# A change to a kernel

A Trainium2 kernel in Tile. Each change is traced through the code before it is run; then its result is given, and at the end why.

## The inputs

From the reference program:

~~~python
kernel_name = 'mk_gnn_ffn_d1_gnn_r8_7ced3d'
~~~

The reference program's inputs, by name, type and shape:

~~~text
x: float32 [12500, 256]
src: int32 [200000]
dst: int32 [200000]
L0_gnn_W1: float32 [256, 256]
L0_gnn_b1: float32 [256]
L0_gnn_W2: float32 [256, 256]
L0_gnn_b2: float32 [256]
L0_gnn_W3: float32 [256, 256]
L0_gnn_b3: float32 [256]
L0_ffn_attention_mask: float32 [8, 1, 1, 512]
L0_ffn_wr: float32 [256, 1]
L0_ffn_br: float32 [1]
L0_ffn_w1: float32 [256, 1024]
L0_ffn_b1: float32 [1024]
L0_ffn_w2: float32 [1024, 256]
L0_ffn_b2: float32 [256]
~~~

## The kernel

This version passes the check below. Parts that the changes do not touch are left out, as marked.

~~~python
import math
from contextlib import ExitStack
import concourse.bass as bass
import concourse.tile as tile
from concourse import mybir
from concourse._compat import with_exitstack
from concourse.bass import ds
F32 = mybir.dt.float32
BF16 = mybir.dt.bfloat16
I32 = mybir.dt.int32
AF = mybir.ActivationFunctionType
OP = mybir.AluOpType
AX = mybir.AxisListType
DVE = mybir.EngineType.DVE
P = 128
N = 12500
D = 256
E = 200000
H = 4 * D
NB = (N + P - 1) // P
TAIL = N - (NB - 1) * P
GT = 4
GE = GT * P
NT = (E + P - 1) // P
NG = (NT + GT - 1) // GT
TC = (NT + P - 1) // P
UG = (E + NB * (GE - 1)) // GE
UT = UG * GT
# ... lines 29 to 40 left out
WB = 4
NP = 4
HOT = NP * WB
PASSES = (3, NP, 2)
# ... lines 45 to 53 left out
    return int((E * p - 5 * math.sqrt(E * p * (1 - p))) // GE)
def groups_done(blocks):
    p = math.sqrt(min(blocks * P / N, 1.0))
    return min(NG, -int(-(E * p + 5 * math.sqrt(E * p * (1 - p))) // GE))
def pairs(b0):
    b = b0
    while b < NB:
        n = 1 if b + 2 >= NB and TAIL < P else min(2, NB - b)
# ... lines 62 to 68 stand in the diff
    ctx: ExitStack,
    tc: tile.TileContext,
    x: bass.AP,
    src: bass.AP,
    dst: bass.AP,
    gw1: bass.AP,
    gb1: bass.AP,
    gw2: bass.AP,
    gb2: bass.AP,
    gw3: bass.AP,
    gb3: bass.AP,
    wr: bass.AP,
    br: bass.AP,
    w1: bass.AP,
    b1: bass.AP,
    w2: bass.AP,
    b2: bass.AP,
    out: bass.AP,
):
    nc = tc.nc
    DC = D // P
    HK = H // P
    const = ctx.enter_context(tc.tile_pool(name="const", bufs=1))
    small = ctx.enter_context(tc.tile_pool(name="small", bufs=2))
    dram = ctx.enter_context(tc.tile_pool(name="dram", bufs=1, space=bass.MemoryType.DRAM))
    slots = dram.tile([P * UT, 2], I32, name="slots")
    counts = [dram.tile([NS, P, 2 * WB, HB * U], BF16, name=f"counts{p}") for p in range(NP)]
    owns = [dram.tile([NB * P, D], F32, name=f"own{i}") for i in range(3)]
    ys = dram.tile([NB * P, 2, D], F32, name="ys")
    tables = [dram.tile([NB * P, PARTS * D], BF16, name=f"table{i}") for i in range(3)]
    def rows(v, n):
        return bass.AP(tensor=v.tensor, offset=v.offset, ap=[[0, P], [1, n]])
# ... lines 101 to 112 left out
    before = const.tile([P, P], F32, name="before")
    nc.vector.tensor_scalar(before, col_less, 0.0, None, op0=OP.is_gt)
# ... lines 115 to 123 left out
    graph = of_graph.enter_context(tc.tile_pool(name="graph", bufs=1))
# ... lines 125 to 128 left out
    block_at = graph.tile([1, UG], I32, name="block_at")
    ring_at = graph.tile([1, 2, NG], I32, name="ring_at")
    cnt = graph.tile([P, NB], F32, name="cnt")
    unruly = graph.tile([1, 1], I32, name="unruly")
    bad = const.tile([P, 9], F32, name="bad")
    nc.vector.memset(bad, 0.0)
# ... lines 135 to 143 left out
    nc.vector.tensor_scalar(by_parity[:, :, 1], iota[:, :NB], float(NB), None, op0=OP.add)
# ... lines 145 to 151 left out
    nc.vector.tensor_scalar(odd_at, odd, float(NB), None, op0=OP.mult)
    own_half = graph.tile([P, P], F32, name="own_half")
    nc.vector.tensor_scalar(own_half, iota, float(U), None, op0=OP.is_ge)
# ... lines 155 to 161 left out
    def layer_product(pool, i):
        wt = pool.tile([P, DC, D], F32, name="gw", bufs=1)
# ... lines 164 to 169 left out
    def groups():
        b = 0
        while b < NB:
            n = min(GB, NB - b)
            if b + n == NB and TAIL < P and n > 1:
                n -= 1
            yield b, n
            b += n
# ... lines 178 to 183 left out
    def load_x(to):
        if TAIL < P:
            nc.gpsimd.memset(to[:, NB - 1, :], 0.0)
        for b, n in groups():
            move_rows(nc.sync, x, to[:, b : b + n, :], b, n, False)
    def first_stats(work, of):
# ... lines 190 to 192 left out
        def squares(b, n):
            for j in range(b, b + n):
                dump = work.tile([P, D], F32, name="dump")
                nc.scalar.activation(
                    dump, of[:, j, :], AF.Square, bias=less[:, j : j + 1], accum_out=square[:, j : j + 1]
                )
        last = None
        for b, n in groups():
            for j in range(b, b + n):
                dump = work.tile([P, D], F32, name="dump")
                nc.scalar.activation(dump, of[:, j, :], AF.Identity, accum_out=total[:, j : j + 1])
            nc.scalar.mul(less[:, b : b + n], total[:, b : b + n], -1.0 / D)
            if last is not None:
# ... lines 206 to 213 left out
    def in_lanes(steps):
        lanes = []
        steps = iter(steps)
        while True:
            lanes = [lane for lane in lanes if next(lane, "end") != "end"]
            lane = next(steps, None)
            if lane is not None:
                next(lane)
                lanes.append(lane)
            elif not lanes:
                break
    of_first = ExitStack()
    first_pool = of_first.enter_context(tc.tile_pool(name="first", bufs=2))
# ... lines 227 to 235 left out
    with ExitStack() as s:
        edges = s.enter_context(tc.tile_pool(name="tiles", bufs=1))
        psum = s.enter_context(tc.tile_pool(name="ps_tiles", bufs=2, space=bass.MemoryType.PSUM))
        nc.gpsimd.memset(lo, -1.0)
        of = []
        full = TC * P if E == TC * P * P else (TC - 1) * P
        for k, (v, fill) in enumerate(((dst, -1), (src, 0))):
# ... lines 243 to 246 left out
            more = E // P - full
            if more:
                nc.sync.dma_start(
                    raw[:more, TC - 1, :], v[full * P : (full + more) * P].rearrange("(t e) -> t e", e=P)
                )
            if ER:
                nc.sync.dma_start(
                    raw[more : more + 1, TC - 1, :ER], v[E - ER : E].rearrange("(t e) -> t e", t=1)
# ... lines 255 to 257 left out
            of.append(rawf)
        with nc.allow_non_contiguous_dma(reason="one target of each group"):
            q = NG // (DT // GT)
            nc.sync.dma_start(
                first_of[:q, :],
                bass.AP(tensor=dst.tensor, offset=dst.offset, ap=[[DT * P, q], [GE, DT // GT]]),
            )
            r = NG - q * (DT // GT)
            if r:
                nc.sync.dma_start(
                    first_of[q : q + 1, :r],
                    bass.AP(tensor=dst.tensor, offset=dst.offset + q * DT * P, ap=[[DT * P, 1], [GE, r]]),
# ... lines 270 to 272 left out
        for k, to in ((0, dt), (1, idx)):
            for c in range(0, TC, 4):
                n = min(4, TC - c)
                pt = psum.tile([P, 4, P], F32, name="pt0")
                for j in range(n):
                    nc.tensor.transpose(pt[:, j, :], of[k][:, c + j, :], ident)
# ... lines 279 to 286 left out
        if ER:
            no = edges.tile([P, 1], F32, name="no")
            nc.vector.tensor_scalar(no, dt[:, NT - 1 : NT], 0.0, float(2 * P), op0=OP.min, op1=OP.mult)
            nc.vector.tensor_tensor(lo[:, NT - 1 : NT], li[:, NT - 1 : NT], no, OP.add)
        p0 = psum.tile([P, NG], F32, name="p0")
        nc.tensor.matmul(p0, ones[0:1, :], dt[0:1, 0 : NG * GT : GT], start=True, stop=True)
        g0 = edges.tile([P, NG], I32, name="g0")
        nc.vector.tensor_copy(g0, p0)
        r0 = edges.tile([P, NG], I32, name="r0")
        nc.vector.tensor_scalar(r0, g0, P - 1, None, op0=OP.bitwise_and)
        rf = edges.tile([P, NG], F32, name="rf")
        nc.vector.tensor_copy(rf, r0)
        nc.vector.tensor_scalar(here[:, :NG], rf, pcol, None, op0=OP.is_le)
        nc.vector.tensor_scalar(there[:, :NG], rf, pcol, None, op0=OP.is_gt)
        b0 = edges.tile([1, NG], I32, name="b0")
        nc.vector.tensor_scalar(b0, g0[0:1, :], 7, None, op0=OP.logical_shift_right)
        nc.vector.tensor_scalar(block_at[:, :NG], b0, float(NB - 1), float(D), op0=OP.min, op1=OP.mult)
        b1_ = edges.tile([1, NG], I32, name="b1_")
        nc.vector.tensor_scalar(b1_, b0, 1, None, op0=OP.add)
        for k, v in enumerate((b0, b1_)):
            slot_k = edges.tile([1, NG], I32, name=f"slot{k}")
            nc.vector.tensor_scalar(slot_k, v, R - 1, None, op0=OP.bitwise_and)
            nc.vector.tensor_scalar(ring_at[:, k, :], slot_k, float(D), None, op0=OP.mult)
        far = edges.tile([P, NG, GT], F32, name="far")
        nc.vector.tensor_tensor(
            far, dt[:, : NG * GT].rearrange("p (g t) -> p g t", t=GT),
            p0[:, :, None].to_broadcast([P, NG, GT]), OP.subtract,
        )
        farf = far.rearrange("p g t -> p (g t)")
        nc.vector.scalar_tensor_tensor(farf, farf, -float(P - 1), farf, op0=OP.add, op1=OP.mult)
        if NT < NG * GT:
# ... lines 318 to 320 left out
        nc.vector.tensor_reduce(bad[:, 0:1], farf, AX.X, OP.max)
        least = edges.tile([1, NG], F32, name="least")
        nc.gpsimd.memset(least, -1.0)
        ends = [b + n for b, n in pairs(min(PASSES) * WB)] + [h * WB for h in PASSES]
        for e in sorted(set(ends)):
            if groups_done(e) < NG:
                nc.gpsimd.memset(least[:, groups_done(e) : groups_done(e) + 1], float(e * P))
        nc.vector.tensor_tensor(least, p0[0:1, :], least, OP.is_lt)
        nc.vector.tensor_reduce(bad[0:1, 8:9], least, AX.X, OP.max)
        for k, h in enumerate(sorted(set(PASSES))):
            t = first_group(h * WB) * GT
            nc.vector.tensor_scalar(bad[:, 2 + k : 3 + k], dt[:, t - 1 : t], float(h * WB * P), None, op0=OP.is_ge)
    with ExitStack() as s:
        hot = s.enter_context(tc.tile_pool(name="hot0", bufs=3))
        edges = s.enter_context(tc.tile_pool(name="count", bufs=1))
        ps_c = s.enter_context(tc.tile_pool(name="ps_c", bufs=1, space=bass.MemoryType.PSUM))
# ... lines 337 to 351 left out
        nc.vector.tensor_reduce(
            per, pcnt.rearrange("p w (g t) -> p g w t", t=GT), AX.X, OP.add
# ... lines 354 to 363 left out
        ps_d = s.enter_context(tc.tile_pool(name="ps_d", bufs=1, space=bass.MemoryType.PSUM))
        pdeg = ps_d.tile([P, NB], F32, name="pdeg")
        for g in range(DT // GT):
            for k, op in ((0, OP.is_ge), (1, OP.is_lt)):
# ... lines 368 to 376 left out
    def sort_edges():
        with ExitStack() as s:
            edges = s.enter_context(tc.tile_pool(name="edges", bufs=1))
            hot = s.enter_context(tc.tile_pool(name="hot", bufs=2))
            work = s.enter_context(tc.tile_pool(name="work", bufs=2))
            slot = edges.tile([P, UT, 2], I32, name="slot")
# ... lines 383 to 404 left out
            if ER:
                sent = edges.tile([P, 1], F32, name="sent")
                nc.vector.tensor_scalar(sent, pcol, float(ER), float(2 * NB), op0=OP.is_ge, op1=OP.mult)
                nc.vector.tensor_tensor(hi[:, EC:NCOL], hi[:, EC:NCOL], sent, OP.add)
            nc.gpsimd.memset(slot[:, :, 0], 0)
            nc.gpsimd.memset(slot[:, :, 1], -1)
            nc.sync.dma_start(slots.rearrange("(p u) k -> p (u k)", p=P), slot.rearrange("p u k -> p (u k)"))
            def one_hot(of, c, n, width, name):
                t = hot.tile([P, HC if name != "rank" else RC, width], BF16, name=f"oh_{name}")
                nc.vector.tensor_tensor(
                    t[:, :n, :],
                    of[:, c : c + n, None].to_broadcast([P, n, width]),
# ... lines 417 to 421 left out
            with tc.tile_pool(name="ps_deg", bufs=1, space=bass.MemoryType.PSUM) as psum:
                pdeg = psum.tile([P, NB], F32, name="pdeg2")
# ... lines 424 to 430 left out
                pn = psum.tile([P, 1], F32, name="pn")
                nc.tensor.matmul(pn[:NB], cnt, ones[:, 0:1], start=True, stop=True)
                n_i = edges.tile([P, 1], I32, name="n_i")
                nc.vector.tensor_scalar(n_i[:NB], pn[:NB], float(GE - 1), None, op0=OP.add)
# ... lines 435 to 438 left out
                pb = psum.tile([1, NB], F32, name="pb")
                nc.tensor.matmul(pb, n_t[:NB], before[:NB, :NB], start=True, stop=True)
                nc.vector.tensor_scalar(base, pb, float(GE), None, op0=OP.mult)
                pe = psum.tile([P, 1], F32, name="pe")
# ... lines 443 to 448 left out
                pu = psum.tile([1, UG], F32, name="pu")
                nc.tensor.matmul(pu, ones[:NB, 0:1], past[:NB, :], start=True, stop=True)
                nc.vector.tensor_scalar(block_at, pu, float(NB - 1), float(D), op0=OP.min, op1=OP.mult)
            nc.vector.memset(here, 1.0)
            nc.vector.memset(there, 0.0)
            psum = s.enter_context(tc.tile_pool(name="ps_sort", bufs=2, space=bass.MemoryType.PSUM))
            def rank(c, n, base, pos):
                oh = one_hot(hi, c, n, NB, "rank")
                pr = psum.tile([P, RC + 1, NB], F32, name="pr")
# ... lines 458 to 467 left out
                nc.vector.tensor_reduce(pos, own[:, :n, :], AX.X, OP.add)
                return nxt
            scattered = []
            def scatter(c, n, pos):
# ... lines 472 to 476 left out
                nc.vector.scalar_tensor_tensor(
                    at[:, :n], pi[:, 1, :n], float(UT), pi[:, 2, :n], op0=OP.mult, op1=OP.add
                )
                for j in range(n):
                    m = ER if c + j == EC else P
                    st = nc.gpsimd.indirect_dma_start(
                        out=slots,
                        out_offset=bass.IndirectOffsetOnAxis(ap=at[:m, j : j + 1], axis=0),
# ... lines 485 to 487 left out
                    tc.declare_no_dep(st.ins, group="scatter", reason="each edge has a place of its own")
                    tc.add_to_no_dep_group("scatter", st.ins)
                    scattered.append(st.ins.name)
# ... lines 491 to 497 left out
            ld = nc.sync.dma_start(slot.rearrange("p u k -> p (u k)"), slots.rearrange("(p u) k -> p (u k)", p=P))
            landed = mybir.DependencyInfo(mybir.DependencyClass.Sync, mybir.DependencyReason.DATA)
            for name in scattered:
                tc.add_manual_dep(ld.ins, name, landed, reason="every edge is in its place")
            nc.vector.tensor_copy(idx, slot[:, :, 0])
            nc.vector.tensor_copy(lo, slot[:, :, 1])
    with tc.tile_pool(name="begin", bufs=1) as work, tc.tile_pool(
        name="ps_b", bufs=1, space=bass.MemoryType.PSUM
    ) as psum:
        pt = psum.tile([P, 1], F32, name="pt_b")
# ... lines 508 to 510 left out
        pa = psum.tile([P, HOT], F32, name="pa_b")
# ... lines 512 to 514 left out
        nc.vector.tensor_scalar(reach, pa, float(E - P * len(CHUNKS)), None, op0=OP.is_gt)
        nc.vector.tensor_reduce(bad[:, 4:5], reach, AX.X, OP.max)
        nc.vector.tensor_scalar(begin, pa, float(E - P * len(CHUNKS)), None, op0=OP.min)
        for c in range(1, len(CHUNKS)):
            nc.vector.tensor_scalar(more_at[:, c - 1 : c], begin[:, 0:1], float(c * P), None, op0=OP.add)
        cap = work.tile([P, HOT], F32, name="cap")
        nc.vector.memset(cap[:, 1:PAIRED], float(P))
        nc.vector.memset(cap[:, PAIRED:], float(U))
        have = work.tile([P, len(CHUNKS)], F32, name="have")
        for c, m in enumerate(CHUNKS):
            nc.vector.memset(have[:, c : c + 1], float(m))
        nc.vector.tensor_scalar(have, have, pcol, float(P), op0=OP.is_gt, op1=OP.mult)
        nc.vector.tensor_reduce(cap[:, 0:1], have, AX.X, OP.add)
        over = work.tile([P, HOT], F32, name="over")
        nc.vector.tensor_scalar(cap[:, 0:1], cap[:, 0:1], -1.0, None, op0=OP.add)
        nc.vector.tensor_tensor(over, cnt[:, :HOT], cap, OP.is_gt)
        nc.vector.tensor_reduce(bad[:, 5:6], over, AX.X, OP.max)
# ... lines 532 to 537 left out
    upper = {}
    lower = {}
# ... lines 540 to 542 left out
    def sums_of(i, b, n, work, sums):
        kind, t = sums
        if kind == "whole":
# ... lines 546 to 548 left out
        yield
        yield
        yield
        at = b % R if kind == "ring" else b
        nc.vector.tensor_tensor(own[:, :n, :], own[:, :n, :], t[:, at : at + n, :], OP.add)
        if kind == "ring":
            clear(b, n, t)
        return own
    def next_rows(i, b, n, pools, sums):
        work, turn, prod, w = pools
        s = yield from sums_of(i, b, n, work, sums)
# ... lines 560 to 572 left out
        yield
        pt = turn.tile([P, 2, DC, P], F32, name="pt")
        for j in range(n):
            for c in range(DC):
                nc.tensor.transpose(pt[:, j, c, :], z[:, j, c * P : (c + 1) * P], ident)
        zt = work.tile([P, 2, DC, P], F32, name="zt")
        if i < 0:
            nc.vector.tensor_copy(zt[:, :n], pt[:, :n])
        else:
            nc.scalar.copy(zt[:, :n], pt[:, :n])
        yield
        ph = prod.tile([P, 2, D], F32, name="ph")
        for j in range(n):
            for c in range(DC):
                nc.tensor.matmul(
                    ph[:, j, :], zt[:, j, c, :], w["w"][:, c, :], start=(c == 0), stop=(c == DC - 1)
                )
        yield
# ... lines 591 to 598 left out
        yield
# ... lines 600 to 602 left out
        yield
        nc.vector.tensor_tensor(parts[:, :n, 2, :], rest[:, :n, :], parts[:, :n, 1, :], OP.subtract)
        nc.sync.dma_start(
            tables[i + 1][b * P : (b + n) * P, :].rearrange("(n p) d -> p n d", p=P),
            parts[:, :n].rearrange("p n k d -> p n (k d)"),
        )
        yield
    def first_table(w, of):
# ... lines 611 to 619 stand in the diff
        if sums[0] == "whole":
# ... lines 621 to 627 stand in the diff
                t, s[:, j, :], dis[:, b + j : b + j + 1], w["b"], op0=OP.mult, op1=OP.add
            )
            nc.vector.tensor_tensor(both[:, j, 1, :], t, xt[:, j, :], OP.add)
        mv = small.tile([P, 2, 2], F32, name="mv2")
        for j in range(n):
            st = small.tile([P, nc.vector.BN_STATS_DIM], F32, name="st")
            nc.vector.bn_stats(st, both[:, j, 1, :])
            nc.vector.bn_aggr(mv[:, j, :], st)
        sd = small.tile([P, 2], F32, name="sd2")
        nc.scalar.activation(sd[:, :n], mv[:, :n, 1], AF.Sqrt, bias=eps)
# ... lines 638 to 644 stand in the diff
                z[:, j, :], a, mv[:, j, 0:1], rs[:, j : j + 1], op0=OP.subtract, op1=OP.mult
            )
            t = work.tile([P, D], F32, name="t")
            nc.vector.scalar_tensor_tensor(
                t, z[:, j, :], 1.0, w["r"], op0=OP.mult, op1=OP.mult, accum_out=weight[:, b + j : b + j + 1]
            )
            nc.vector.tensor_tensor(a, a, z[:, j, :], OP.add)
        yield
        pt = turn.tile([P, DC, 2, P], F32, name="pt")
# ... lines 654 to 662 stand in the diff
            for k in range(k0, k0 + 2):
                for c in range(DC):
                    nc.tensor.matmul(
                        ph[:, k - k0, : n * P], w["1"][:, c, k * P : (k + 1) * P], zt[:, c, :n, :],
                        start=(c == 0), stop=(c == DC - 1),
                    )
# ... lines 669 to 675 stand in the diff
                nc.tensor.matmul(
# ... lines 677 to 690 stand in the diff
        g = min(under_way[0], NG - 1)
        upper[g] = min(upper.get(g, NB), b + R - 1)
    def sum_groups(i, g0, g1, last, to, msg, work, psum, beside=None):
        kind, t = to
        tf = t.rearrange("p b d -> p (b d)")
        for g in range(g0, g1):
            if (g - g0) % VG == 0:
                n = min(VG, g1 - g)
                at = [
                    nc.values_load_multi_w_load_instructions(
# ... lines 701 to 703 left out
                        max_val=most,
                        skip_runtime_bounds_check_because="never negative, and held to the last block",
                    )[1]
                    for row, most in (
                        ((ring_at[:, 0, :], (R - 1) * D), (ring_at[:, 1, :], (R - 1) * D)) if kind == "ring"
                        else ((block_at, (NB - 1) * D),)
# ... lines 710 to 714 left out
            for j in range(tiles):
                m.append(msg.tile([P, PARTS * D], BF16, name="m"))
                nc.gpsimd.indirect_dma_start(
# ... lines 718 to 720 left out
                    in_offset=bass.IndirectOffsetOnAxis(ap=idx[:, u + j : u + j + 1], axis=0),
# ... lines 722 to 724 left out
            if (g - g0) % 2 == 0:
                pm2 = psum.tile([P, 2, D], F32, name="pm")
            pm = pm2[:, (g - g0) % 2, :]
            for j in range(tiles):
# ... lines 729 to 733 left out
                if beside is not None and j < tiles - 1:
                    beside(g, (g - g0 + (j + 1) / tiles) / (g1 - g0))
            now = [a[(g - g0) % VG] for a in at]
            under_way[0] = g
            for mask, b in ((here, now[0]), (there, now[1] if kind == "ring" else now[0] + D)):
                sums = tf[:, ds(b, D)]
                nc.vector.scalar_tensor_tensor(sums, pm, mask[:, g : g + 1], sums, op0=OP.mult, op1=OP.add)
            under_way[0] = g + 1
            if beside is not None:
                beside(g + 1, (g + 1 - g0) / (g1 - g0))
    edge_at = bass.AP(tensor=src.tensor, offset=src.offset, ap=[[E, 1], [1, E]])
    def build_pools(s):
        return [s.enter_context(p) for p in (
            tc.tile_pool(name="list", bufs=2), tc.tile_pool(name="keys", bufs=2), tc.tile_pool(name="hots", bufs=6),
            tc.tile_pool(name="unit", bufs=2), tc.tile_pool(name="ps_unit", bufs=2, space=bass.MemoryType.PSUM),
        )]
    def pass_pools(s):
        return [s.enter_context(p) for p in (
            tc.tile_pool(name="rows", bufs=5), tc.tile_pool(name="cols", bufs=2), tc.tile_pool(name="back", bufs=1),
            tc.tile_pool(name="ps_hot", bufs=1, space=bass.MemoryType.PSUM),
        )]
    def build_cost(p):
        cost = 0
        for w in range(p * WB, (p + 1) * WB):
            cost += 2 * (len(CHUNKS) if w == 0 else 1)
            cost += sum(CHUNKS) if w == 0 else P if w < PAIRED else U
        return cost
    def build_counts(p, turn, work, keep, hot, unit, ps_u):
        if True:
            def listed(w, c, m, keys):
# ... lines 764 to 766 left out
                nc.gpsimd.indirect_dma_start(
                    out=raw[:m, :], out_offset=None, in_=edge_at,
                    in_offset=bass.IndirectOffsetOnAxis(ap=at, axis=1),
# ... lines 770 to 775 left out
                if paired:
                    for k in range(2):
                        nc.vector.tensor_scalar(
                            valid[:, k * U : (k + 1) * U], iota[:, :U], deg_odd[:, k, w : w + 1], None, op0=OP.is_lt
# ... lines 780 to 788 left out
                else:
                    limit = work.tile([P, 1], F32, name="limit_l")
                    nc.vector.tensor_scalar(limit, deg_of[:, w : w + 1], -float(c * P), None, op0=OP.add)
                    nc.vector.tensor_scalar(valid, iota, limit, None, op0=OP.is_lt)
# ... lines 793 to 796 left out
                pl = turn.tile([P, 2, P], F32, name="pt")
# ... lines 798 to 802 left out
            for w in range(p * WB, (p + 1) * WB):
# ... lines 804 to 806 left out
                keys = keep.tile([P, 2, sum(chunks)], F32, name="keys0" if w == 0 else "keys", bufs=1 if w == 0 else 2)
                for c, m in enumerate(chunks):
                    listed(w, c, P if paired else m, keys[:, :, first_col[c] : first_col[c] + m])
                    yield 2
                width = 2 * NB if paired else NB
                for h in range(2):
                    a = unit.tile([P, NB, U], BF16, name="a")
                    for j in range(0, U, 4):
                        pa = ps_u.tile([P, NB, 4], F32, name="pa")
                        most = 1
                        for k in range(0, 4, width // NB):
                            node = h * U + j + k
                            col = node * NB // width
                            cs = [c for c, m in enumerate(chunks) if col < m]
                            most = max(most, len(cs))
                            for c in cs:
# ... lines 823 to 834 left out
                                yield 1
                        nc.scalar.copy(a[:, :, j : j + 4], pa)
                        if most > 2:
                            top = hot.tile([P, 1], F32, name="top")
                            nc.vector.tensor_reduce(top, pa.rearrange("p n j -> p (n j)"), AX.X, OP.max)
                            nc.vector.scalar_tensor_tensor(
                                bad[:, 6:7], top, 255.0, bad[:, 6:7], op0=OP.is_gt, op1=OP.max
                            )
                    nc.vector.tensor_tensor(a[:, w, :], a[:, w, :], ident[:, h * U : (h + 1) * U], OP.add)
                    nc.sync.dma_start(
                        counts[w // WB][:, :, w % WB * 2 + h, :].rearrange("c l x -> l c x"),
                        a.rearrange("p (c n) j -> p c (n j)", c=NS),
                    )
    def hot_pass(i, p, turn, dones, rows_p, cols_p, back, ps):
        if True:
            sums = [ps.tile([P, WB * P], F32, name=f"sum{h}") for h in range(2)]
            t_cols = {}
            def load(c):
                if c < NS:
                    t_cols[c] = cols_p.tile([P, 2 * WB, HB, U], BF16, name="t_cols")
                    nc.sync.dma_start(t_cols[c].rearrange("p u n j -> p u (n j)"), counts[p][c])
            load(0)
            for c in range(NS):
                load(c + 1)
                for n in range(HB):
# ... lines 860 to 862 left out
                    for h in range(2):
                        for part in range(PARTS):
                            f = part * D + h * P
                            nc.tensor.matmul(
                                sums[h], t_row[:, f : f + P], t_cols[c][:, :, n, :],
                                start=(b == 0 and part == 0), stop=(b == NB - 1 and part == PARTS - 1),
                            )
                        yield 2
            for h in range(2):
                turned = back.tile([P, WB * P], F32, name=f"turned{h}")
                nc.scalar.copy(turned, sums[h])
                sums[h] = turned
                yield 2
            for k in range(0, WB, 2):
                pk = turn.tile([P, 2, DC, P], F32, name="pt")
                for j in range(2):
                    for h in range(2):
                        nc.tensor.transpose(pk[:, j, h, :], sums[h][:, (k + j) * P : (k + j + 1) * P], ident)
                done = dones.tile([P, 2, D], F32, name="done")
                nc.vector.tensor_copy(done.rearrange("p n d -> p (n d)"), pk.rearrange("p n c d -> p (n c d)"))
                yield 2
                yield (p * WB + k, 2, ("whole", done))
    def sorted_check():
        with tc.tile_pool(name="order", bufs=1) as work:
            two = []
            full = (TC - 1) * P
            for k, fill in ((0, -1), (1, N)):
# ... lines 890 to 893 left out
                left = E - k - full * P
                m = left // P
# ... lines 896 to 898 left out
                if left > m * P:
                    nc.sync.dma_start(
                        t[m : m + 1, TC - 1, : left - m * P], v[(full + m) * P : E - k].rearrange("(t e) -> t e", t=1)
                    )
                two.append(t)
            down = work.tile([P, TC, P], F32, name="down")
            nc.vector.tensor_tensor(down, two[0], two[1], OP.is_gt)
            yield 4
            nc.vector.tensor_reduce(bad[:, 1:2], down.rearrange("p c e -> p (c e)"), AX.X, OP.max)
            yield 4
    def layer_pools(s, bufs):
        msg = s.enter_context(tc.tile_pool(name="msg", bufs=bufs))
        work = s.enter_context(tc.tile_pool(name="ohs", bufs=5))
        psum = s.enter_context(tc.tile_pool(name="ps_sum", bufs=2, space=bass.MemoryType.PSUM))
        return msg, work, psum
    def after_pools(s, bufs=1, banks=1):
        work = s.enter_context(tc.tile_pool(name="after", bufs=bufs))
        turn = s.enter_context(tc.tile_pool(name="ps_turn", bufs=banks, space=bass.MemoryType.PSUM))
        prod = s.enter_context(tc.tile_pool(name="ps_prod", bufs=banks, space=bass.MemoryType.PSUM))
        return work, turn, prod
    def layer_weights(s, i):
        pool = s.enter_context(tc.tile_pool(name=f"weights{i}", bufs=1))
        w = {"b": on_all(pool, layer_w[i][1], D, "gb")}
        if i < 2:
            w["w"] = layer_product(pool, i + 1)
        else:
            w["r"] = on_all(pool, wr, D, "wrt")
            w["b2"] = on_all(pool, b2, D, "b2t")
            w["1"] = pool.tile([P, DC, H], F32, name="w1t")
            nc.scalar.dma_start(w["1"], w1.rearrange("(c p) h -> p c h", p=P))
# ... lines 929 to 933 left out
    def layer(i):
        hot_blocks = PASSES[i] * WB
        g_first = first_group(hot_blocks)
        waiting = [(groups_done(b + n), b, n, ("ring", ring)) for b, n in pairs(hot_blocks)]
        made = BUILT[i]
        before_now = sum(BUILT[:i])
        junk = (hot_blocks - R // 2, R // 2)
# ... lines 941 to 950 stand in the diff
            def all_parts():
                builds = [(before_now + k, build_cost(before_now + k)) for k in range(made)]
                passes = list(range(PASSES[i]))
                ready = before_now
                side = sorted_check() if i == 1 else None
                while passes or builds:
                    b = p = None
                    b_cost = p_cost = 0
                    if builds:
                        k, b_cost = builds.pop(0)
                        b = build_counts(k, mine[1], *for_build)
                    if passes and passes[0] < ready:
                        k = passes.pop(0)
                        p_cost = pass_cost
                        p = hot_pass(i, k, mine[1], dones, *for_pass)
                    done_b = done_p = 0
                    while b is not None or p is not None:
                        if p is None or (b is not None and done_b * p_cost <= done_p * b_cost):
                            step = next(b, None)
                            if step is None:
                                b = None
                                ready += 1
                                continue
                            done_b += step
                            yield step
                        else:
                            step = next(p, None)
                            if step is None:
                                p = None
                            elif isinstance(step, tuple):
                                waiting.append((0, *step))
                            else:
                                done_p += step
                                yield step
                    if side is not None:
                        yield from side
                        side = None
            cost = PASSES[i] * pass_cost + sum(build_cost(before_now + k) for k in range(made)) + (8 if i == 1 else 0)
            it = all_parts()
            done = 0
# ... lines 991 to 1008 stand in the diff
                    junk_at = None
# ... lines 1010 to 1016 stand in the diff
                    done += step
# ... lines 1018 to 1039 stand in the diff
        with ExitStack() as s:
            whole = s.enter_context(tc.tile_pool(name="whole", bufs=1)).tile([P, NB + 1, D], F32, name="acc")
            load_x(whole)
            with tc.tile_pool(name="first2", bufs=2) as work:
                first_norm(*first_stats(work, whole))
                first_table(layer_product(work, 0), whole)
            for i in range(3):
                with ExitStack() as t:
                    w = layer_weights(t, i)
                    nc.vector.memset(whole, 0.0)
                    with ExitStack() as u:
                        sum_groups(i, 0, UG, UT, ("all", whole), *layer_pools(u, 12))
# ... lines 1052 to 1066 stand in the diff
                loaded[b] = work.tile([P, GB, 2, D], F32, name="y4")
# ... lines 1068 to 1074 stand in the diff
            bits = weight.bitcast(I32)
            sign = sel.tile([P, NB], I32, name="sign")
            nc.vector.tensor_scalar(
                sign, bits, 31, -(1 << 31), op0=OP.arith_shift_right, op1=OP.bitwise_or
            )
            key = sel.tile([P, NB], I32, name="key")
            nc.vector.tensor_tensor(key, bits, sign, OP.bitwise_xor)
            half = sel.tile([P, 2, NB], I32, name="half")
# ... lines 1083 to 1088 left out
            if TAIL < P:
                valid = sel.tile([P, 1], F32, name="valid")
                nc.vector.tensor_scalar(valid, pcol, float(TAIL), None, op0=OP.is_lt)
# ... lines 1092 to 1095 left out
            def count(keys, than, op):
# ... lines 1097 to 1099 left out
                total = psum.tile([P, 1], F32, name="total")
                nc.tensor.matmul(total, ones, own, start=True, stop=True)
                return total
            def kth(keys, k, name):
                cur = sel.tile([P, 1], F32, name=f"cur_{name}")
                nc.vector.memset(cur, 0.0)
                for bit in (12, 8, 4, 0):
                    own = small.tile([P, 15], F32, name="own15")
                    to = small.tile([P, 15], F32, name="to")
                    nc.vector.tensor_scalar(to, iota_1f[:, :15], float(1 << bit), cur, op0=OP.mult, op1=OP.add)
                    for j in range(15):
                        hit = small.tile([P, NB], F32, name="hit")
# ... lines 1112 to 1117 stand in the diff
                    step = small.tile([P, 1], F32, name="step")
                    nc.vector.tensor_scalar(enough, total, k, None, op0=OP.is_ge, op1=OP.add, accum_out=step)
                    nc.vector.scalar_tensor_tensor(cur, step, float(1 << bit), cur, op0=OP.mult, op1=OP.add)
                return cur
            def left(k, total, name):
                t = sel.tile([P, 1], F32, name=name)
                nc.vector.tensor_scalar(t, total, k, -1.0, op0=OP.subtract, op1=OP.mult)
                return t
            iota_1f = sel.tile([P, 16], F32, name="iota_1f")
            nc.vector.tensor_scalar(iota_1f, iota[:, :16], 1.0, None, op0=OP.add)
            chi = kth(khi, float(KSEL), "hi")
            k_lo = left(float(KSEL), count(khi, chi, OP.is_gt), "k_lo")
# ... lines 1130 to 1134 left out
            k_tie = left(k_lo, count(klo, clo, OP.is_gt), "k_tie")
            tie = sel.tile([P, NB], F32, name="tie")
            nc.vector.tensor_scalar(tie, klo, clo, None, op0=OP.is_equal)
            pc = psum.tile([P, 1], F32, name="total")
# ... lines 1139 to 1141 left out
            prior = psum.tile([P, NB], F32, name="prior")
            nc.tensor.matmul(prior, before, tie, start=True, stop=False)
            nc.tensor.matmul(prior, n_tie[:NB].to_broadcast([NB, P]), before[:NB, :NB], start=False, stop=True)
            taken = sel.tile([P, NB], F32, name="taken")
            nc.vector.tensor_scalar(taken, prior, k_tie, None, op0=OP.is_lt)
            nc.vector.tensor_tensor(taken, taken, tie, OP.mult)
            for k, c in ((khi, chi), (klo, clo)):
                more = sel.tile([P, NB], F32, name="more")
                nc.vector.tensor_scalar(more, k, c, None, op0=OP.is_gt)
# ... lines 1151 to 1166 stand in the diff
    of_first.close()
    with tc.tile_pool(name="ring", bufs=1) as of_ring:
        ring = of_ring.tile([P, R, D], F32, name="ring")
        nc.vector.memset(ring, 0.0)
        for i in range(3):
            layer(i)
    with tc.tile_pool(name="order2", bufs=1) as work:
        bound = work.tile([1, 2, NG], F32, name="bound")
        nc.gpsimd.memset(bound[:, 0, :], float(NB * D))
        nc.gpsimd.memset(bound[:, 1, :], -1.0)
        for g, b in upper.items():
            if b < NB:
                nc.gpsimd.memset(bound[:, 0, g : g + 1], float((b - 1) * D))
        for g, b in lower.items():
            nc.gpsimd.memset(bound[:, 1, g : g + 1], float(b * D))
        wrong = work.tile([1, 2, NG], F32, name="wrong")
# ... lines 1183 to 1189 stand in the diff
        any_bad = work.tile([P, 1], F32, name="any_bad")
        nc.vector.tensor_reduce(any_bad, bad, AX.X, OP.max)
        nc.vector.tensor_scalar(any_bad, any_bad, 0.0, None, op0=OP.is_gt)
        pb = psum.tile([1, 1], F32, name="pb_f")
        nc.tensor.matmul(pb, any_bad, ones[:, 0:1], start=True, stop=True)
        nc.vector.tensor_scalar(unruly, pb, 1.0, None, op0=OP.min)
    is_unruly = nc.values_load(
# ... lines 1197 to 1205 left out
def kernel(**inputs):
# ... lines 1207 to 1211 left out
    for name in _INS:
# ... lines 1213 to 1216 left out
        args.append(nc.dram_tensor(f"in_{name}_dram", a.shape, mybir.dt.from_np(a.dtype), kind="ExternalInput").ap())
    args.append(nc.dram_tensor("out_0_dram", (N, D), F32, kind="ExternalOutput").ap())
# ... lines 1219 to 1222 left out
~~~

## The check

Each version is built for the chip and then run in the instruction-level simulator with its race detector on. The run must end, and the outputs must be finite and agree with the reference within bounds. A version can fail by a data race, a semaphore race, a deadlock, NaN or inf, wrong values, a read of memory that it has not written, or a refusal by the build. The simulator fills memory that was never written with NaN and refuses most reads of bytes that still belong to an earlier tile. Tile gives a tile its slot at its first write; tiles of one tag take their slots in the order in which the code first writes them, while other ready work may be reordered; a deadlock over slots is found when the kernel is built.

## Change 1, to the kernel above

~~~diff
--- before.py
+++ after.py
@@ -62,7 +62,8 @@
         yield b, n
         b += n
 R = 16
-YB = 18
+KEPT = 88
+YB = 7
 PARTS = 3
 @with_exitstack
 def kernel_body(
@@ -611,9 +612,9 @@
         with ExitStack() as s:
             pools = (*after_pools(s, 3, 3), {"w": w})
             in_lanes(next_rows(-1, b, n, pools, ("whole", of)) for b, n in pairs(0))
-    def last_rows(b, n, pools, sums):
+    def last_rows(b, n, pools, sums, kept, kept_rows, ffns):
         work, turn, prod, w = pools
-        xt = work.tile([P, 2, D], F32, name="xt2")
+        xt = work.tile([P, 2, D], F32, name="xt2", bufs=2)
         if b + n == NB and TAIL < P:
             nc.vector.memset(xt[:, :n, :], 0.0)
         move_rows(nc.scalar, x, xt[:, :n, :], b, n, False)
@@ -621,7 +622,8 @@
             yield
             yield
         s = yield from sums_of(2, b, n, work, sums)
-        both = work.tile([P, 2, 2, D], F32, name="both", bufs=2)
+        keep = kept is not None and b >= KEPT
+        both = kept.tile([P, n, 2, D], F32, name=f"both{b}") if keep else work.tile([P, 2, 2, D], F32, name="both", bufs=3)
         for j in range(n):
             t = work.tile([P, D], F32, name="t")
             nc.vector.scalar_tensor_tensor(
@@ -638,7 +640,7 @@
         yield
         rs = small.tile([P, 2], F32, name="rs2")
         nc.vector.reciprocal(rs[:, :n], sd[:, :n])
-        z = work.tile([P, 2, D], F32, name="z")
+        z = work.tile([P, 2, D], F32, name="z", bufs=2)
         for j in range(n):
             a = both[:, j, 1, :]
             nc.vector.tensor_scalar(
@@ -654,9 +656,14 @@
         for j in range(n):
             for c in range(DC):
                 nc.tensor.transpose(pt[:, c, j, :], z[:, j, c * P : (c + 1) * P], ident)
-        zt = work.tile([P, DC, 2, P], F32, name="zt")
+        zt = kept.tile([P, DC, n, P], F32, name=f"zt{b}") if keep else work.tile([P, DC, 2, P], F32, name="zt", bufs=3)
         nc.scalar.copy(zt[:, :, :n, :], pt[:, :, :n, :])
-        yield "ffn"
+        ffns.append((b, n, zt, both, keep))
+        if keep:
+            kept_rows[b] = n, both
+        yield
+    def ffn_rows(b, n, zt, both, keep, pools):
+        work, turn, prod, w = pools
         ht = work.tile([P, HK, 2 * P], F32, name="ht")
         for k0 in range(0, HK, 2):
             ph = prod.tile([P, 2, 2 * P], F32, name="ph3", bufs=2)
@@ -669,7 +676,7 @@
                 nc.scalar.activation(
                     ht[:, k, : n * P], ph[:, k - k0, : n * P], AF.Gelu_apprx_tanh, bias=w["b1"][:, k : k + 1]
                 )
-            yield "ffn"
+            yield
         py = prod.tile([P, 2, D], F32, name="py", bufs=1)
         for j in range(n):
             for k in range(HK):
@@ -677,14 +684,13 @@
                     py[:, j, :], ht[:, k, j * P : (j + 1) * P], w["2"][:, k, :], start=(k == 0), stop=(k == HK - 1)
                 )
                 if k == HK // 2 - 1:
-                    yield "ffn"
-            yield "ffn"
+                    yield
+            yield
         for j in range(n):
             nc.vector.tensor_tensor(both[:, j, 0, :], py[:, j, :], w["b2"], OP.add)
-        nc.sync.dma_start(ys[b * P : (b + n) * P, :, :].rearrange("(n p) k d -> p n k d", p=P), both[:, :n])
-        yield "ffn"
-    def after(i, b, n, pools, sums):
-        return next_rows(i, b, n, pools, sums) if i < 2 else last_rows(b, n, pools, sums)
+        if not keep:
+            nc.sync.dma_start(ys[b * P : (b + n) * P, :, :].rearrange("(n p) k d -> p n k d", p=P), both[:, :n])
+        yield
     under_way = [0]
     def clear(b, n, ring):
         nc.vector.memset(ring[:, b % R : b % R + n, :], 0.0)
@@ -941,10 +947,14 @@
         lower[g_first] = max(lower.get(g_first, 0), junk[0])
         with ExitStack() as s:
             w = layer_weights(s, i)
-            pools = layer_pools(s, (30, 30, 20)[i])
             mine = (*after_pools(s), w)
             dones = s.enter_context(tc.tile_pool(name="dones", bufs=WB))
+            kept = s.enter_context(tc.tile_pool(name="kept", bufs=1)) if i == 2 else None
+            ffns = []
+            ffn = []
+            kept_rows = {}
             h = ExitStack()
+            pools = layer_pools(h, (30, 30, 20)[i])
             for_pass = pass_pools(h)
             for_build = build_pools(h) if made else None
             pass_cost = 4 * NB + 4 + WB
@@ -991,18 +1001,28 @@
             slot = 0
             lanes = []
             junk_at = groups_done(hot_blocks)
-            def go_on(g):
+            def after(b, n, sums):
+                return next_rows(i, b, n, mine, sums) if i < 2 else last_rows(b, n, mine, sums, kept, kept_rows, ffns)
+            def go_on(g, most=1):
                 for lane in list(lanes):
-                    if lane is lanes[0] or lane[1] != "ffn":
-                        lane[1] = next(lane[0], "end")
-                        if lane[1] == "end":
-                            lanes.remove(lane)
-                if not lanes or (len(lanes) == 1 and lanes[0][1] == "ffn"):
+                    if next(lane, "end") == "end":
+                        lanes.remove(lane)
+                if len(lanes) < most:
                     ready = next((x for x in waiting if x[0] <= g), None)
                     if ready is not None:
                         waiting.remove(ready)
-                        lanes.append([after(i, *ready[1:3], mine, ready[3]), None])
-                        lanes[-1][1] = next(lanes[-1][0])
+                        lanes.append(after(*ready[1:]))
+                        next(lanes[-1])
+            def ffn_on(all_of_them=False):
+                if not ffn:
+                    k = next((x for x in ffns if all_of_them or not x[4]), None)
+                    if k is None:
+                        return False
+                    ffns.remove(k)
+                    ffn.append(ffn_rows(*k, mine))
+                if next(ffn[0], "end") == "end":
+                    ffn.clear()
+                return True
             def beside(g, share):
                 nonlocal done, slot, junk_at
                 if junk_at is not None and g >= junk_at:
@@ -1010,7 +1030,7 @@
                     b0 = junk[0]
                     for b in range(b0, b0 + junk[1], 2):
                         clear(b, 2, ring)
-                while done < min(1.0, share / 0.88) * cost:
+                while done < min(1.0, share / (0.88 if i < 2 else 0.55)) * cost:
                     step = next(it, None)
                     if step is None:
                         break
@@ -1018,22 +1038,26 @@
                 slot += 1
                 if i == 2 or slot % 2 == 0:
                     go_on(g)
+                if i == 2 and (slot % 2 == 0 or len([x for x in ffns if not x[4]]) > 1):
+                    ffn_on()
             sum_groups(i, g_first, NG, NT, ("ring", ring), *pools, beside=beside)
             for _ in it:
                 pass
             if i == 2:
                 while lanes or waiting:
-                    go_on(NG)
+                    go_on(NG, 2)
+                    ffn_on()
                 h.close()
+                choose_and_add(lambda: ffn_on(True), kept_rows)
             else:
                 for lane in lanes:
-                    for _ in lane[0]:
+                    for _ in lane:
                         pass
                 with ExitStack() as t:
                     left = list(waiting)
                     h.close()
-                    more = (*after_pools(t, 2, 2), w)
-                    in_lanes(after(i, b, n, more, of) for _, b, n, of in left)
+                    mine = (*after_pools(t, 2, 2), w)
+                    in_lanes(after(b, n, of) for _, b, n, of in left)
     def any_order():
         sort_edges()
         degrees_done()
@@ -1052,15 +1076,18 @@
                     mine = (*after_pools(t, 1 if i == 2 else 2, 1 if i == 2 else 2), w)
                     if i == 2:
                         for b, n in pairs(0):
-                            for _ in after(i, b, n, mine, ("all", whole)):
+                            ffns = []
+                            for _ in last_rows(b, n, mine, ("all", whole), None, None, ffns):
+                                pass
+                            for _ in ffn_rows(*ffns[0], mine):
                                 pass
                     else:
-                        in_lanes(after(i, b, n, mine, ("all", whole)) for b, n in pairs(0))
-        choose_and_add()
-    def choose_and_add():
+                        in_lanes(next_rows(i, b, n, mine, ("all", whole)) for b, n in pairs(0))
+        choose_and_add(lambda: False, {})
+    def choose_and_add(beside, kept_rows):
         with ExitStack() as s:
             sel = s.enter_context(tc.tile_pool(name="sel", bufs=1))
-            psum = s.enter_context(tc.tile_pool(name="ps_sel", bufs=2, space=bass.MemoryType.PSUM))
+            psum = s.enter_context(tc.tile_pool(name="ps_sel", bufs=1, space=bass.MemoryType.PSUM))
             work = s.enter_context(tc.tile_pool(name="add", bufs=YB))
             loaded = {}
             def load(b, n):
@@ -1068,7 +1095,8 @@
                 nc.sync.dma_start(
                     loaded[b][:, :n], ys[b * P : (b + n) * P, :, :].rearrange("(n p) k d -> p n k d", p=P)
                 )
-            ahead = list(groups())
+            ahead = [x for x in groups() if x[0] not in kept_rows and (not kept_rows or x[0] < KEPT)]
+            in_hbm = list(ahead)
             while ahead and len(loaded) < YB:
                 load(*ahead.pop(0))
             nc.vector.tensor_scalar(weight, weight, brt, None, op0=OP.add)
@@ -1112,6 +1140,8 @@
                         nc.vector.tensor_scalar(
                             hit, keys, to[:, j : j + 1], None, op0=OP.is_ge, op1=OP.add, accum_out=own[:, j : j + 1]
                         )
+                    for _ in range(3):
+                        beside()
                     total = psum.tile([P, 15], F32, name="total15")
                     nc.tensor.matmul(total, ones, own, start=True, stop=True)
                     enough = small.tile([P, 15], F32, name="enough")
@@ -1151,16 +1181,23 @@
                 nc.vector.tensor_tensor(taken, taken, more, OP.add)
             factor = sel.tile([P, NB], F32, name="factor")
             nc.vector.tensor_tensor(factor, taken, weight, OP.mult)
-            for k, (b, n) in enumerate(groups()):
-                if ahead and k > 0:
-                    load(*ahead.pop(0))
-                y = loaded[b]
+            def combine(y, b, n):
                 for j in range(n):
                     nc.vector.scalar_tensor_tensor(
                         y[:, j, 0, :], y[:, j, 0, :], factor[:, b + j : b + j + 1], y[:, j, 1, :],
                         op0=OP.mult, op1=OP.add,
                     )
                 move_rows(nc.scalar, out, y[:, :n, 0, :], b, n, True)
+            for k, (b, n) in enumerate(in_hbm):
+                if ahead and k > 0:
+                    load(*ahead.pop(0))
+                combine(loaded[b], b, n)
+                for _ in range(3):
+                    beside()
+            while beside():
+                pass
+            for b, (n, y) in sorted(kept_rows.items()):
+                combine(y, b, n)
     degrees_done()
     first_norm(*of_x)
     first_table(first_w, x_all)
@@ -1183,7 +1220,6 @@
         nc.vector.tensor_tensor(wrong[:, 0, :], block_at[:, :NG], bound[:, 0, :], OP.is_gt)
         nc.vector.tensor_tensor(wrong[:, 1, :], block_at[:, :NG], bound[:, 1, :], OP.is_lt)
         nc.vector.tensor_reduce(bad[0:1, 7:8], wrong.rearrange("p k g -> p (k g)"), AX.X, OP.max)
-    choose_and_add()
     with tc.tile_pool(name="flag", bufs=1) as work, tc.tile_pool(
         name="ps_flag", bufs=1, space=bass.MemoryType.PSUM
     ) as psum:
~~~

### Trace

1. Hunks in order.
 - `KEPT = 88`, `YB = 7`: constants for the final stage; the `add` pool shrinks.
 - `last_rows`: new arguments; `xt2` bufs 2, `both` bufs 3 or a kept tile `both{b}`; `z` bufs 2; `zt` bufs 3 or `zt{b}`; the FFN is split off into `ffn_rows` and queued in `ffns`.
 - `ffn_rows`: tags `ht`, `ph3`, `py`; the `ys` store happens only if not `keep`.
 - `layer`: `layer_pools` moves into `h`; a `kept` pool is opened for i == 2; new `after`, `go_on(most)`, `ffn_on`; hot share 0.55.
 - Layer end: drain loop, `h.close()`, then `choose_and_add` while the layer's pools are open.
 - `any_order`: direct calls, and `choose_and_add(lambda: False, {})`.
 - `choose_and_add`: psum bufs 1, `in_hbm`, `combine`, `beside` calls; the top-level call is removed.

2. Which blocks are kept? NB = 98 and TAIL = 12500 - 97*128 = 84. Layer 2 has hot_blocks = 2*4 = 8. `pairs(8)` gives 8, 10, ..., 94 with n = 2; at 96, `b + 2 >= NB` gives n = 1, then 97 with n = 1. So `kept_rows` has 88, 90, 92, 94 (n = 2), 96 and 97 (n = 1). Hot blocks 0..7 arrive as pairs and are never kept.

3. Do `in_hbm` and `kept_rows` cover every block once? `groups()` steps by GB, whose line is left out; the tile name `y4` suggests 4. With 4, the groups below 88 are 0, 4, ..., 84, which is 22 groups ending exactly at block 87. A step of 2 also ends there. The filter `x[0] < KEPT` drops 88, 92, 96, 97, which the kept rows hold. No block is lost or doubled for these sizes.

4. Are the kept shapes used consistently? `both` is `[P, n, 2, D]`, indexed `[:, j, 0, :]` and `[:, j, 1, :]` for j < n. `zt` is `[P, DC, n, P]`, written by `nc.scalar.copy(zt[:, :, :n, :], pt[:, :, :n, :])` and read as `zt[:, c, :n, :]`. PSUM in, SBUF out on ScalarE is legal. Each tag has one tile in its pool, so nothing overwrites it before `combine`.

5. Is `both[:, j, 0, :]` of a kept row written before `combine` reads it? The writer is `nc.vector.tensor_tensor(both[:, j, 0, :], py[:, j, :], w["b2"], OP.add)` in `ffn_rows`. `while beside(): pass` runs until `ffn_on(True)` returns False, which needs `ffn` empty and no entry left in `ffns`. The call that meets "end" clears `ffn` and still returns True, so the next call fetches the next entry. Six entries are all emitted before `sorted(kept_rows.items())`.

6. Harder question: can a non-kept FFN still be queued when `choose_and_add` loads `ys`? The loop is `while lanes or waiting`, which does not test `ffns` or `ffn`. A store emitted after the load would leave the load reading unwritten DRAM, so the schedule must be counted.
 NT = 1563, NG = 391. `beside` runs 4 times per full group (three inside, one after). By `math.sqrt(blocks * P / N)`, block 88 ends near p = 0.949 and block 86 near 0.938, so late blocks take about 2 groups each, 16 slots a pair. From group ~372, where pair 86 becomes ready, to 391 there are about 19 groups, or 75 slots.
 A ring lane takes roughly 7 to 9 steps; an FFN takes 4 + 4 + 1 yields and one end call, 10 calls. `ffn_on` runs on every even slot, and on every slot when two or more non-kept entries wait.

7. Trips by hand. Early: pair 8 becomes ready near p = 0.32; pairs are then about 13 groups, 50 slots, apart, giving 25 even-slot FFN calls for 10 needed. Middle: hot rows arrive by share 0.55 as four extra blocks. `next((x for x in waiting if x[0] <= g), None)` prefers ring pairs, yet each pair leaves most slots idle, so hot blocks are taken soon after. Late: 8 even-slot calls per 16 slots against 10 needed leaves a backlog growing by 2 calls a pair, until two wait and every slot works: 16 calls. The backlog thus stays near two entries and one in progress, at most about 30 calls, when pair 86's lane ends. About 60 slots remain during kept pairs, with over 30 calls, and the drain loop adds more for the last kept lanes. The stores of 0..87 are then emitted before the loads. The loop condition alone does not guarantee this; the count closes it with some margin.

8. Does a ready hot pass slip past that? At share 0.55 all of `it` has been stepped, so `waiting` receives its four `done` blocks near group 265. `dones` has WB = 4 buffers and layer 2 yields 2 passes times 2 tiles, so none waits on a slot.

9. Slots: four non-kept `both` tiles may be live (lane, two queued, one running) against bufs 3. Is there a cycle? The fourth first write waits for the oldest FFN, whose tiles are `ht`, `ph3`, `py` and its own `both`, `zt`. None of those instructions reads anything of the waiting lane, and FFNs allocate in queue order. Other ready work may go ahead, so the wait ends. Two lanes under `go_on(NG, 2)` follow one code order with lag, so their tags are taken in lane order; the first lane needs nothing from the second.

10. PSUM at the final stage: `pt` 2*2*128*4 = 2 KiB is one bank; `ph3` 2*256*4 is one bank, two buffers; `py` one. That is four. `ps_sel` at bufs 2 fitted eight banks, so it holds at most four tags; at bufs 1 it needs at most four. The sum is at most 8, the Trainium skill's page on PSUM giving eight banks of 2 KiB. During the sums, `ps_sum` 2 and `ps_hot` 2 with these four also make 8, as before; moving `layer_pools` changes no count.

11. Does bufs 1 lock the selection? `total15` is read by `enough` before the next trip; `count(...)` is consumed by `left` before tag `total` is written again. Lines 1130 to 1134 and 1139 to 1141 are left out. What is printed shows no held tile across a reuse.

12. SBUF. With GB = 4 the `add` pool goes from 18*8 = 144 KiB to 56 KiB, freeing 88. Newly resident at that time: ring 16, weights about 19, `after` about 41, `dones` 8, `kept` 20 + 10 = 30, about 114 KiB together. The constants' shapes are left out, so the total cannot be formed. `h.close()` returns msg, ohs, rows, cols and back first. This remains the open risk.

13. YB loop: seven loads up front; at k = 1 group 7 takes group 0's slot after its `combine` and output DMA. Fifteen later loads end at k = 15, always six ahead.

14. `weight`: last written by `accum_out` in `last_rows`, all emitted when `lanes` is empty, then `weight + brt`. `any_order` rewrites it through `last_rows` before its own call. `out` written twice is ordered by Tile. Its `choose_and_add` gets `{}`, so all groups load from `ys`, which its `keep = False` path stores.

15. Names: `mine` is rebound only in the i < 2 branch after the old lanes are drained; generators hold their own argument. `under_way`, `upper`, `lower` keep their use, and slow lanes would only raise `bad`.

16. Weighing: no certain fault follows. The riskiest new access is the early `ys` load, closed by the slot count of step 7 rather than by a loop test; SBUF space in step 12 comes next. The forecast is a pass, with H and G as the remaining ways to fail.

Verdict before the run: it passes the check (chance of passing: 70 in 100).

### Result

The version produced NaN or inf.

~~~text
NonfiniteError: ys_71 has 131072 nan elements, 50%
~~~

## Trying a fix

131072 elements are one pair of blocks (2 * 128 * 2 * 256); as 50% they are half of a four-block `ys` read: one pair was never stored. In `hot_pass`, the last `yield 2` precedes the tuple for blocks 6 and 7. It brings `done` to `cost`, so `beside` stops stepping `it`; `for _ in it` appends that pair only after `sum_groups`. Steps 7 and 8 counted it as early. Its lane thus runs in the drain, whose condition, `while lanes or waiting`, ignores `ffns` and `ffn`. When the lane ends, its FFN has at most begun, and `choose_and_add` loads blocks 4 to 7 before the store is emitted. This repair finishes every non-kept FFN before that call. Draining there covers any late pair, whereas stepping `it` earlier would still rest on a count.

~~~diff
--- before.py
+++ after.py
@@ -1048,4 +1048,6 @@
                     go_on(NG, 2)
                     ffn_on()
+                while ffn_on():
+                    pass
                 h.close()
                 choose_and_add(lambda: ffn_on(True), kept_rows)
~~~

`ffn_on()` without its flag starts only non-kept entries and returns False once none is queued or running. All stores to `ys` are then emitted before its loads, and the six kept FFNs still run inside `choose_and_add`. No tile, tag or PSUM bank is added. The build already accepted the slots and space. What remains is a fault in the selection or in `combine` that the NaN hid; none is visible in the printed lines. Chance of passing: 88 in 100.

The patched version passed the check.

The pass confirms that the late non-kept FFNs were the fault; it was not run on a chip. The message names no blocks, and `BUILT` is left out, but the printed code settles the pair. Layer 1 runs all `NP` passes, each only once its counts are built, and `counts` has just `NP` entries, so layer 2 builds nothing. Its last counted step is therefore the `yield 2` before the tuple of blocks 6 and 7, and no non-kept lane starts after theirs. The patch cures the order of store and load. It gives up interleaving that late FFN with the selection. The late append of the pair remains, and is now harmless.

## Why change 1 failed

The rule is in the code: Tile orders accesses to `ys` as the program emits them, so a load emitted before its store reads bytes never written. On a chip (not run) the load would take whatever DRAM held, giving wrong rows. Before the change, the lane itself ran the FFN and emitted the store, so `while lanes or waiting` covered it.

The trace in hindsight. Step 6 asked the right question; step 7 closed it wrongly: "The stores of 0..87 are then emitted before the loads." It followed pair 86 and assumed that hot blocks "are taken soon after". Step 8 supplied that assumption: "`waiting` receives its four `done` blocks near group 265". The tuple after the last counted yield cannot arrive then, since layer 2 builds nothing. Step 7 also counted "four extra blocks", where the two passes of layer 2 bring eight, in four pairs.

Printed code showed this: `yield 2` stands before `yield (p * WB + k, 2, ("whole", done))`, and `waiting.append` runs only on the next resume. Counting the drain after that lane would have shown one `ffn_on()` per trip against about ten needed. Step 16 then rested on the same count. Step 12's space doubt was not what the message reported, and the patched version fitted.

To carry over. When a store moves from a lane into a separate queue, check that every queued entry whose store the load needs, the running one included, has emitted it before that load, whether the drain loop tests for this or a second loop finishes them. Trace the last item of the producing generator, including what runs only on the resume after its final counted yield.
